# A change to a kernel

A Trainium2 kernel in raw Bass. Each change is traced through the code before it is run; then its result is given, and at the end why.

## The inputs

From the reference program:

~~~python
kernel_name = 'mk_early_fusion_d1_tok_img768_r4_259458'
~~~

The reference program's inputs, by name, type and shape:

~~~text
x: float32 [8, 3, 224, 224]
txt: float32 [8, 128, 192]
L0_tok_w: float32 [192, 768]
L0_tok_b: float32 [192]
L0_tok_cls_token: float32 [1, 1, 192]
L0_tok_pos_embedding: float32 [1, 730, 192]
L0_attn_W1: float32 [192, 384]
L0_attn_b1: float32 [384]
L0_attn_W2: float32 [192, 384]
L0_attn_b2: float32 [384]
L0_attn_conv_w: float32 [384, 1, 4]
L0_attn_conv_b: float32 [384]
L0_attn_Wf: float32 [384, 192]
L0_attn_bf: float32 [192]
L0_attn_A: float32 [384, 16]
L0_attn_WB: float32 [384, 16]
L0_attn_bB: float32 [16]
L0_attn_WC: float32 [384, 16]
L0_attn_bC: float32 [16]
L0_attn_WD: float32 [384, 384]
L0_attn_bD: float32 [384]
L0_attn_Dvec: float32 [384]
L0_ffn_phi: float32 [192, 64, 1]
L0_ffn_scale: float32 [1]
L0_ffn_w1: float32 [64, 192, 768]
L0_ffn_b1: float32 [64, 768]
L0_ffn_w2: float32 [64, 768, 192]
L0_ffn_b2: float32 [64, 192]
~~~

## The kernel

This version passes the check below. Parts that the changes do not touch are left out, as marked.

~~~python
from contextlib import ExitStack
import concourse.bass as bass
from concourse import mybir
F32 = mybir.dt.float32
F32R = mybir.dt.float32r
ALU = mybir.AluOpType
ACT = mybir.ActivationFunctionType
AX = mybir.AxisListType
B = 8
P = 128
D = 192
HALF = D // 2
HID = 384
CT = HID // P
TAPS = 4
GRID = 27
NPATCH = GRID * GRID
NIMG = NPATCH + 1
NTXT = 128
SEQ = NIMG + NTXT
BLOCKS = (GRID + 1) * GRID
CH = 3
TILES = 7
TOK = TILES * P
LASTP = NPATCH - 5 * P
CLS = 5 * P + LASTP
TXT0 = 6 * P
SPLIT = 430
LSPLIT = TOK // 2
EXP = 64
FF = 768
KJ = FF // P
GROUP = 8
NG = EXP // GROUP
PAIRS = GROUP // 2
# ... lines 36 to 42 stand in the diff
SEG = ((0, NIMG), (TXT0, TOK))
def now(x):
    return x() if callable(x) else x
def build(nc, xp, txt, wt, tb, cls, pos, w1, w2, chan, wf, bf, phi, scale, ew1, eb1, ew2, eb2, out):
    with ExitStack() as ctx:
        def sb(name, shape, dt=F32):
            return ctx.enter_context(nc.sbuf_tensor(name, shape, dt))
        def sem(name):
            return ctx.enter_context(nc.semaphore(name))
        H = sb("H", [P, B, TILES, D])
# ... lines 53 to 55 left out
        ident = sb("ident", [P, P])
# ... lines 57 to 59 left out
        stage_lo = nc.alloc_sbuf_tensor_at("stage_lo", [P, EARLY, UNIT], F32, offset=stage_lo_at)
        base = stage_lo_at + EARLY * UNIT * 4
        end = now(nc.sbuf_usable_end)
        def arena():
            at = [base]
            def take(name, shape, dt=F32):
                size = 4
                for n in shape[1:]:
                    size *= n
                t = nc.alloc_sbuf_tensor_at(name, shape, dt, offset=at[0])
# ... lines 70 to 104 stand in the diff
        sd1 = one("sd1", [P, TILES])
        rs1 = one("rs1", [P, TILES])
# ... lines 107 to 131 left out
        SEL = two("SEL", [P, 96])
        YS = two("YS", [P, PAIRS, 2 * D])
        YB = two("YB", [P, B, D])
        low_lo = nc.alloc_sbuf_tensor_at("low_lo", [P, EARLY, UNIT], F32R, offset=stage_lo_at)
        low_hi = nc.alloc_sbuf_tensor_at("low_hi", [P, SLOTS - EARLY, UNIT], F32R, offset=base)
        def stage(s):
            return stage_lo[:, s, :] if s < EARLY else stage_hi[:, s - EARLY, :]
        def low(s):
            return low_lo[:, s, :] if s < EARLY else low_hi[:, s - EARLY, :]
        PS = ctx.enter_context(nc.psum_tensor("PS", [P, 8, 512], F32))
        def bank(i):
            return PS[:, i, :]
        def slot(first, t):
            return PS[:, first + t // 2 % 2, (t % 2) * 256:(t % 2) * 256 + D]
# ... lines 146 to 160 stand in the diff
        xb_done = [sem("xb_done0"), sem("xb_done1")]
        xb_used = [sem("xb_used0"), sem("xb_used1")]
        le_ready, max_ready, exp_done, pad_done, rec_done, d_ready = (sem(n) for n in ("le_ready", "max_ready", "exp_done", "pad_done", "rec_done", "d_ready"))
# ... lines 164 to 180 stand in the diff
        def hold(eng, held):
            eng.sem_inc(held, 1)
        def load_w1(sp, s, e0):
            dst = stage(s).rearrange("p (k h) -> p k h", k=3)
            sp.dma_start(dst[:, 0:2, :], ew1[bass.ds(e0, 2), 0:P, :].rearrange("e d h -> d e h")).then_inc(staged[s], 16)
            sp.dma_start(dst[0:64, 2, :], ew1[bass.ds(e0, 1), P:D, :].rearrange("e d h -> (e d) h")).then_inc(staged[s], 16)
            sp.dma_start(dst[64:P, 2, :], ew1[bass.ds(e0 + 1, 1), P:D, :].rearrange("e d h -> (e d) h")).then_inc(staged[s], 16)
        def load_w2(sp, s, e0):
            dst = stage(s).rearrange("p (c e n) -> p c e n", c=3, e=2)
# ... lines 190 to 195 stand in the diff
                n_const = [0]
                def const(dst, src):
                    sp.dma_start(dst, src).then_inc(in_const, 16)
                    n_const[0] += 1
                def load_x(b):
# ... lines 201 to 208 stand in the diff
                sp.dma_start(TBb[:, :], tb.unsqueeze(0).broadcast_to([P, D])).then_inc(in_pos, 16)
                sp.dma_start(CB[0:LASTP, :], tb.unsqueeze(0).broadcast_to([LASTP, D])).then_inc(in_pos, 16)
                sp.dma_start(CB[LASTP:LASTP + 1, :], cls).then_inc(in_pos, 16)
                const(H[:, :, 6, :], txt.rearrange("b p d -> p b d"))
                const(W12[:, :, 0:HID], w1.rearrange("(s q) h -> q s h", s=2))
                const(W12[:, :, HID:2 * HID], w2.rearrange("(s q) h -> q s h", s=2))
                const(CHAN[:, :, :], chan)
                const(Wf[:, :, :], wf.rearrange("(c p) d -> p c d", p=P))
                const(BF[:, :], bf.unsqueeze(0).broadcast_to([P, D]))
                const(PHI[:, :, :], phi.rearrange("(s q) n o -> q s (n o)", s=2))
                const(SC[:, :], scale.unsqueeze(0).broadcast_to([HALF, 1]))
                const(b1T[:, :, :], eb1)
                const(b2e[:, :], eb2)
# ... lines 222 to 232 stand in the diff
                nc.gpsimd.memset(ident[:, :], 0.0).then_inc(id_ready, 1)
                nc.gpsimd.memset(A[:, :, 0:TAPS - 1], 0.0).then_inc(a_pad, 1)
                nc.gpsimd.memset(AG[:, :, CLS + 1:TXT0], 0.0).then_inc(a_pad, 1)
                pool.wait_ge(id_ready, 1)
                nc.gpsimd.affine_select(out=ident[:, :], in_=ident[:, :], compare_op=ALU.not_equal, fill=1.0,
                                        base=0, pattern=[[-1, P]], channel_multiplier=1).then_inc(id_ready, 1)
                nc.gpsimd.memset(ones[:, :], 1.0).then_inc(id_ready, 1)
                pool.wait_ge(in_const, N_CONST)
                def add_bf(b):
                    pool.wait_ge(norm1, b * TILES + TILES)
# ... lines 243 to 268 left out
            def _(pe):
                def embed(b):
                    pe.wait_ge(in_x, b * 16 + 16)
                    for t in range(6):
                        m = P if t < 5 else LASTP
                        if t % 2 == 0:
                            wait(pe, emb_used, b * 3 + t // 4)
                        for c in range(CH):
                            for r in range(2):
                                at = r * GRID + t * P
                                mm = nc.tensor.matmul(slot(E_BANK, t)[0:m], X[:, c, at:at + m], Wt[:, c, r, :],
# ... lines 280 to 295 stand in the diff
                        c, half = i // 2, i % 2
# ... lines 297 to 304 stand in the diff
                    for t in range(TILES):
                        if t % 2 == 0:
                            wait(pe, wf_used, b * 4 + (t // 2 - 1))
                        for c in range(CT):
                            mm = nc.tensor.matmul(slot(F_BANK, t), AG[:, c, t * P:(t + 1) * P], Wf[:, c, :],
                                                  start=(c == 0), stop=(c == CT - 1))
# ... lines 311 to 348 stand in the diff
                def inputs_turn(s):
                    pe.wait_ge(xs_ready, s * 2)
                    pe.wait_ge(xb_used[0], uses_inputs(s))
                    hold(pe, held_pe)
# ... lines 353 to 368 stand in the diff
                        norm2_rows(b)
                    mixer_in(b, 2, 4)
                    if before:
                        logits(b)
                    mixer_in(b, 4, 6)
# ... lines 374 to 388 stand in the diff
                with pe.Fori(1, B - 1) as b:
                    step(b, True, True)
# ... lines 391 to 394 left out
                softmax_turns(B)
                inputs(B)
                inputs_turn(B)
            @block.scalar
            def _(act):
# ... lines 400 to 419 stand in the diff
                        wait(act, conv_done, b * CT)
                    for i in range(first, last):
                        c, half = i // 2, i % 2
                        lo, hi = (0, SPLIT) if half == 0 else (SPLIT, SEQ)
                        act.wait_ge(w_done, b * 12 + (i + 1))
                        nc.scalar.activation(A[:, c, TAPS - 1 + lo:TAPS - 1 + hi], bank(W_BANK + i % 2)[:, 0:hi - lo], ACT.Identity,
                                             bias=CHAN[:, c, TAPS + 1:TAPS + 2]).then_inc(a_ready, 1)
                        act.wait_ge(a_ready, b * 6 + (i + 1))
                        act.sem_inc(w_used, 1)
# ... lines 429 to 432 left out
                def keep_g(b):
                    for c in range(CT):
                        bias = CHAN[:, c, TAPS + 2:TAPS + 3]
                        act.wait_ge(w_done, b * 12 + (6 + 2 * c + 1))
                        src = bank(W_BANK)
                        nc.scalar.activation(AG[:, c, CLS:CLS + 1], src[:, 0:1], ACT.Silu, bias=bias)
                        nc.scalar.activation(AG[:, c, 0:SPLIT - 1], src[:, 1:SPLIT], ACT.Silu, bias=bias).then_inc(w_used, 1)
                        act.wait_ge(w_done, b * 12 + (6 + 2 * c + 2))
                        src = bank(W_BANK + 1)
                        nc.scalar.activation(AG[:, c, SPLIT - 1:NPATCH], src[:, 0:NIMG - SPLIT], ACT.Silu, bias=bias)
                        nc.scalar.activation(AG[:, c, TXT0:TOK], src[:, NIMG - SPLIT:SEQ - SPLIT], ACT.Silu, bias=bias).then_inc(w_used, 1)
                        act.wait_ge(w_used, b * 12 + (6 + 2 * c + 2))
                        act.sem_inc(g_ready, 1)
                def silu_conv(b):
                    for c in range(CT):
                        act.wait_ge(conv_done, b * CT + (c + 1))
# ... lines 449 to 459 stand in the diff
                    act.sem_inc(xb_used[0], 1)
                def root2_(b):
                    act.wait_ge(var2, b * 2 + 2)
# ... lines 463 to 478 stand in the diff
                def dispatch_exp(s):
                    act.wait_ge(max_ready, s * 4)
                    for i, (lo, hi) in enumerate(SEG):
# ... lines 482 to 490 stand in the diff
                    if before:
                        keep_x2t(b)
                    keep_a(b, 2, 4)
# ... lines 494 to 508 stand in the diff
                    if after:
                        keep_xnt(b + 1)
# ... lines 511 to 521 left out
            def _(dve):
                def row(b, t):
# ... lines 524 to 530 stand in the diff
                    for q in range(3):
                        wait(dve, emb_used, b * 3 + q)
                        dve.wait_ge(emb_done, b * 3 + (q + 1))
                        if q < 2:
                            nc.vector.tensor_tensor(rows(b, q), both(E_BANK, q), PB[:, 2 * q:2 * q + 2, :], ALU.add).then_inc(emb_used, 1)
                        else:
# ... lines 537 to 542 stand in the diff
                    dve.wait_ge(stats1, b * TILES + TILES)
                    hold(dve, held_dve)
                    for t in range(TILES):
                        nc.vector.bn_aggr(mv1[:, t, :], st1[:, t, :]).then_inc(mean1, 1)
                    dve.wait_ge(mean1, b * TILES + TILES)
# ... lines 548 to 556 stand in the diff
                        wait(dve, ag_ready, b * 9 + (3 * c - 6))
                        cv = CV[:, c, :]
                        nc.vector.tensor_scalar(cv, A[:, c, 0:SEQ], CHAN[:, c, 0:1], None, ALU.mult).then_inc(tap_done, 1)
                        for k in range(1, TAPS):
# ... lines 561 to 567 stand in the diff
                            nc.vector.bn_stats(st2[:, t, :], row(b, t)).then_inc(stats2, 1)
                    for q in range(4):
                        wait(dve, wf_used, b * 4 + q)
                        dve.wait_ge(wf_done, b * 4 + (q + 1))
                        if q < 3:
                            nc.vector.tensor_tensor(rows(b, q), both(F_BANK, q), rows(b, q), ALU.add).then_inc(wf_used, 1)
                        else:
                            nc.vector.tensor_tensor(row(b, 6), slot(F_BANK, 6), row(b, 6), ALU.add).then_inc(wf_used, 1)
                        if q > 0:
                            stats(2 * q - 2, 2 * q - 1)
                    dve.wait_ge(wf_used, b * 4 + 4)
                    hold(dve, held_dve)
                    stats(6)
                    dve.wait_ge(stats2, b * TILES + TILES)
                    hold(dve, held_dve)
                    for t in range(TILES):
                        nc.vector.bn_aggr(mv2[:, t, :], st2[:, t, :]).then_inc(mean2, 1)
# ... lines 585 to 590 stand in the diff
                    nc.vector.tensor_tensor(nr2[:, :], sd2[:, 1, :], rs2[:, :], ALU.mult).then_inc(len2, 1)
                    dve.wait_ge(len2, b * 5 + 2)
                    nc.vector.tensor_scalar(nq2[:, :], nr2[:, :], EPS_L2, None, ALU.max).then_inc(len2, 1)
                    dve.wait_ge(len2, b * 5 + 3)
                    nc.vector.reciprocal(ri2[:, :], nq2[:, :]).then_inc(len2, 1)
# ... lines 596 to 602 stand in the diff
                def dispatch_max(s):
                    dve.wait_ge(le_ready, s * 2)
                    for i, (lo, hi) in enumerate(SEG):
                        nc.vector.reduce_max(mx2[EXP:P, i:i + 1], LE[EXP:P, lo:hi], AX.X).then_inc(max_ready, 1)
# ... lines 607 to 609 left out
                    nc.vector.tensor_scalar(nmx[EXP:P, :], mxa[EXP:P, :], -1.0, None, ALU.mult).then_inc(max_ready, 1)
                def dispatch_scale(s):
# ... lines 612 to 615 left out
                    dve.wait_ge(rec_done, s * 2)
# ... lines 617 to 623 stand in the diff
                    nc.vector.tensor_tensor(CS[:, :, :], src, rmx[:, :].unsqueeze(2).broadcast_to([P, TILES, EXP]), ALU.subtract).then_inc(cs_ready, 1)
                    dve.wait_ge(cs_ready, s * 1)
                    dve.sem_inc(xb_used[0], 1)
                def combine_sum(s):
                    dve.wait_ge(ce_ready, s * 1)
                    nc.vector.reduce_sum(rsm[:, :], CE[:, :, 0:EXP], AX.X).then_inc(rsum_done, 1)
# ... lines 630 to 636 stand in the diff
                def keep_xt(s):
                    dve.wait_ge(xb_done[0], uses_inputs(s) + 1)
                    nc.vector.tensor_copy(XT[:, :, bass.ds(s - 1, 1), :].rearrange("p h o n -> p h (o n)"),
                                          bank(X_BANK)[:, 0:2 * EXP].rearrange("p (h n) -> p h n", h=2)).then_inc(xb_used[0], 1)
                dve.wait_ge(in_pos, 6 * 16)
                nc.vector.tensor_tensor(PB[:, 0:5, :], PB[:, 0:5, :], TBb[:, :].unsqueeze(1).broadcast_to([P, 5, D]), ALU.add).then_inc(pos_ready, 1)
# ... lines 643 to 648 stand in the diff
                nc.vector.reciprocal(pn[:, :], pr[:, :]).then_inc(phi_rec, 1)
                dve.wait_ge(phi_rec, 1)
                nc.vector.tensor_scalar(pr[:, :], pn[:, :], SC[:, 0:1], None, ALU.mult).then_inc(phi_sc, 1)
                dve.wait_ge(phi_sc, 1)
# ... lines 653 to 674 stand in the diff
                with dve.Fori(1, B - 1) as b:
# ... lines 676 to 683 left out
        hi_done, lo_done, w_spent = sem("hi_done"), sem("lo_done"), sem("w_spent")
# ... lines 685 to 701 left out
        with nc.Block() as block:
            @block.sync
            def _(sp):
                def load(g, p, second):
                    k = unit_w2(g, p) if second else unit_w1(g, p)
                    wait(sp, w_spent, k * 3 - 21)
                    if second:
# ... lines 709 to 717 stand in the diff
                    for p in range(PAIRS):
                        load(g, p, False)
                        load(g, p, True)
                for p in range(PAIRS):
                    load(NG, p, True)
            @block.gpsimd
            def _(pool):
# ... lines 725 to 732 left out
                def send(g):
                    for p in range(PAIRS):
                        pool.wait_ge(ys_ready, g * PAIRS + (p + 1))
                        for k in range(2):
                            e = 2 * p + k
                            for r in range(2):
                                n = g * GROUP + e + EXP * r
                                dst = YB[n:n + 1, :, :]
# ... lines 741 to 746 left out
            def _(pe):
                def first(g, p):
# ... lines 749 to 752 left out
                    for c in range(3):
# ... lines 754 to 756 left out
                        for n in range(2):
                            cols = slice(n * HID, (n + 1) * HID)
                            for i, w in enumerate((WH[:, ring, cols], low(s)[:, c * CHUNK + n * HID:c * CHUNK + (n + 1) * HID])):
                                mm = nc.tensor.matmul(bank(H_BANK + n)[:, 0:HID], x, w,
                                                      start=(p == 0 and c == 0 and i == 0), stop=(p == PAIRS - 1 and c == 2 and i == 1))
                        mm.then_inc(w_spent, 1)
                def turn(g):
# ... lines 764 to 766 left out
                    for j in range(KJ):
                        at = (j % 3) * 96
                        mm = nc.tensor.matmul(bank(T_BANK + j // 3)[:, at:at + 96], hs[:, :, j], SEL[:, :], start=True, stop=True)
                        if j % 3 == 2:
                            mm.then_inc(t_done, 1)
                def second(g, p):
# ... lines 773 to 777 left out
                    for c in range(3):
                        pe.wait_ge(lo_done, k * 3 + (c + 1))
                        ring = (3 * s + c) % HIS
                        for j in range(2):
                            x = HH[:, 2 * c + j, :, :, :].rearrange("p e r b -> p (e r b)")
                            for i, w in enumerate((WH[:, ring, :], low(s)[:, c * CHUNK:(c + 1) * CHUNK])):
                                w = w.rearrange("p (e j d) -> p e j d", e=2, j=2)[:, :, j, :]
                                mm = nc.tensor.matmul(bank(Y_BANK + p % 2)[:, 0:2 * D], x, w,
# ... lines 786 to 841 left out
            def _(dve):
                def diagonal(g):
# ... lines 844 to 846 left out
                    for part in range(2):
                        for n, (r, s, k, at) in enumerate(((slice(0, P), 0, 0, 0), (slice(0, P), 0, 1, P + 16), (slice(0, 64), 1, 0, 2 * P), (slice(64, P), 1, 1, 2 * P + 16))):
                            src = x[r, s, :, :].rearrange("p b (q k) -> p q b k", k=2)[:, :, :, k]
# ... lines 850 to 959 left out
~~~

## The check

Each version is built for the chip and then run in the instruction-level simulator with its race detector on. The run must end, and the outputs must be finite and agree with the reference within bounds. A version can fail by a data race, a semaphore race, a deadlock, NaN or inf, wrong values, a read of memory that it has not written, or a refusal by the build. The simulator fills memory that was never written with NaN and refuses most reads of bytes that still belong to an earlier tile.

## Change 1, to the kernel above

~~~diff
--- before.py
+++ after.py
@@ -36,7 +36,10 @@
 UNIT = 3 * FF
 CHUNK = UNIT // 3
 SLOTS = 8
-EARLY = 3
+EARLY = 1
+SLOT_AFTER_EMBED = 2
+SLOT_AFTER_MIXER = 4
+SLOT_AFTER_CONV = 5
 HIS = 6
 EPS_LN = 1e-5
 EPS_L2 = 1e-12
@@ -70,35 +73,45 @@
                 at[0] += (size + 31) // 32 * 32
                 assert at[0] <= end, (name, at[0], end)
                 return t
+            take.at = at
             return take
         one = arena()
         X = one("X", [P, CH, BLOCKS])
         Wt = one("Wt", [P, CH, 2, D])
         PB = one("PB", [P, 6, D])
+        PHI = one("PHI", [HALF, 2, EXP])
+        assert one.at[0] >= base + SLOT_AFTER_EMBED * UNIT * 4
+        XNH = one("XNH", [HALF, 2, SEQ], F32R)
+        XNL = one("XNL", [HALF, 2, SEQ], F32R)
+        WLa = one.at[0]
         W12 = one("W12", [HALF, 2, 2 * HID])
+        W12L = nc.alloc_sbuf_tensor_at("W12L", [HALF, 2, 2 * HID], F32R, offset=WLa)
+        W12H = one("W12H", [HALF, 2, 2 * HID], F32R)
+        assert one.at[0] >= base + SLOT_AFTER_MIXER * UNIT * 4
+        A = one("A", [P, CT, TAPS - 1 + SEQ])
+        assert one.at[0] >= base + SLOT_AFTER_CONV * UNIT * 4
+        CV = one("CV", [P, CT, SEQ])
+        assert one.at[0] >= base + (SLOTS - EARLY) * UNIT * 4
         CHAN = one("CHAN", [P, CT, TAPS + 3])
         Wf = one("Wf", [P, CT, D])
         BF = one("BF", [P, D])
-        PHI = one("PHI", [HALF, 2, EXP])
         PHN = one("PHN", [HALF, 2, 2 * EXP])
         SC = one("SC", [HALF, 1])
         pn = one("pn", [HALF, EXP])
         pr = one("pr", [HALF, EXP])
         XN = one("XN", [P, TILES, D])
         XN2 = one("XN2", [P, TILES, D])
-        XNT = one("XNT", [HALF, 2, SEQ])
+        X2T = one("X2T", [HALF, 2, TOK])
         CB, TBb = XN[:, 0, :], XN[:, 1, :]
-        ones = XNT[:, 0, 0:HALF]
-        X2T = one("X2T", [HALF, 2, TOK])
+        ones = CV[0:HALF, 0, 0:HALF]
         PSQ = X2T[:, :, 0:EXP]
-        A = one("A", [P, CT, TAPS - 1 + SEQ])
-        CV = one("CV", [P, CT, SEQ])
         AG = one("AG", [P, CT, TOK])
         LE = one("LE", [P, TOK])
         DT = one("DT", [P, TILES, EXP])
         CS = one("CS", [P, TILES, EXP])
         CE = one("CE", [P, TILES, 2 * EXP])
         XS = one("XS", [EXP, 4 * EXP])
+        nm1 = one("nm1", [P, TILES])
         st1 = one("st1", [P, TILES, 6])
         mv1 = one("mv1", [P, TILES, 2])
         ve1 = one("ve1", [P, TILES])
@@ -146,15 +159,17 @@
         def both(first, q):
             return PS[:, first + q % 2, :].rearrange("p (t n) -> p t n", t=2)[:, :, 0:D]
         W_BANK, E_BANK, F_BANK, X_BANK = 0, 2, 4, 6
+        TURN1 = (E_BANK, E_BANK + 1, X_BANK, X_BANK + 1)
+        TURN2 = (F_BANK, F_BANK + 1, X_BANK, X_BANK + 1)
         H_BANK, T_BANK, Y_BANK, O_BANK = 0, 2, 4, 6
         in_const, in_pos, in_cls = sem("in_const"), sem("in_pos"), sem("in_cls")
-        in_x = sem("in_x")
+        in_x, in_wt, w12_hi, w12_lo = sem("in_x"), sem("in_wt"), sem("w12_hi"), sem("w12_lo")
         pos_ready, cls_ready, zeroed, id_ready, a_pad = (sem(n) for n in ("pos_ready", "cls_ready", "zeroed", "id_ready", "a_pad"))
         phi_sq, phi_sum, phi_root, phi_clip, phi_rec, phi_sc, phi_ready = (sem("phi" + n) for n in "abcdefg")
         emb_done, emb_used = sem("emb_done"), sem("emb_used")
         stats1, mean1, var1, root1, rstd1, norm1 = (sem(n) for n in ("stats1", "mean1", "var1", "root1", "rstd1", "norm1"))
         stats2, mean2, var2, root2, len2, norm2 = (sem(n) for n in ("stats2", "mean2", "var2", "root2", "len2", "norm2"))
-        xnt_ready, x2t_ready = sem("xnt_ready"), sem("x2t_ready")
+        turned, xnt_high, xnt_ready, x2t_ready = sem("turned"), sem("xnt_high"), sem("xnt_ready"), sem("x2t_ready")
         w_done, w_used, a_ready, g_ready = sem("w_done"), sem("w_used"), sem("a_ready"), sem("g_ready")
         tap_done, conv_done, silu_done, ag_ready = sem("tap_done"), sem("conv_done"), sem("silu_done"), sem("ag_ready")
         bf_added, wf_done, wf_used = sem("bf_added"), sem("wf_done"), sem("wf_used")
@@ -164,17 +179,21 @@
         rmax_done, dt_ready, cs_ready, ce_ready, rsum_done, xs_ready = (sem(n) for n in ("rmax_done", "dt_ready", "cs_ready", "ce_ready", "rsum_done", "xs_ready"))
         staged = [sem(f"staged{s}") for s in range(SLOTS)]
         held_pe, held_dve, held_pool = sem("held_pe"), sem("held_dve"), sem("held_pool")
-        PER_STEP = (9, 7)
+        PER_STEP = (7, 5)
         def uses(s, j):
             if isinstance(s, int) and s == B:
-                return 4 + PER_STEP[j] * (B - 1) - 2
-            return s * PER_STEP[j] + (4 - PER_STEP[j])
+                return 2 + PER_STEP[j] * (B - 1) - 1
+            return s * PER_STEP[j] + (2 - PER_STEP[j])
         def uses_norm1(b, j):
             if isinstance(b, int) and b < 2:
-                return 2 * b
-            return uses(b - 1, j) + (6 - j)
+                return b
+            return uses(b - 1, j) + (5 if j == 0 else 4)
+        def turns(b, norm):
+            if norm == 1:
+                return 2 * b if isinstance(b, int) and b < 2 else b * 4 - 2
+            return b * 4 + (4 if not isinstance(b, int) or b < B - 1 else 2)
         def uses_inputs(s):
-            return uses(s, 0) + (8 if not isinstance(s, int) or s < B - 1 else 6)
+            return uses(s, 0) + (6 if not isinstance(s, int) or s < B - 1 else 5)
         def wait(eng, s, n):
             if not isinstance(n, int) or n > 0:
                 eng.wait_ge(s, n)
@@ -190,6 +209,17 @@
             src = ew2[bass.ds(e0, 2), :, :].rearrange("e (p c j) d -> p c e (j d)", c=3, j=2)
             for c in range(3):
                 sp.dma_start(dst[:, c, :, :], src[:, c, :, :]).then_inc(staged[s], 16)
+        def turned_columns(q):
+            if q < 2:
+                return ((slice(1 + q * 256, 257 + q * 256), slice(0, 256)),)
+            if q == 2:
+                return ((slice(513, NIMG), slice(0, P + LASTP)), (slice(0, 1), slice(P + LASTP, P + LASTP + 1)))
+            return ((slice(NIMG, SEQ), slice(0, P)),)
+        def load_unit(sp, k):
+            if k < PAIRS or k % 2 == 0:
+                load_w1(sp, k, 2 * k if k < PAIRS else GROUP + k - PAIRS)
+            else:
+                load_w2(sp, k, k - PAIRS - 1)
         with nc.Block() as block:
             @block.sync
             def _(sp):
@@ -201,8 +231,8 @@
                     if not (isinstance(b, int) and b == 0):
                         sp.wait_ge(emb_done, b * 3)
                     sp.dma_start(X[:, :, :], xp[bass.ds(b, 1), :, :, :].rearrange("o p c n -> (o p) c n")).then_inc(in_x, 16)
+                sp.dma_start(Wt[:, :, :, :], wt).then_inc(in_wt, 16)
                 load_x(0)
-                const(Wt[:, :, :, :], wt)
                 sp.dma_start(PB[:, 0:5, :], pos[1:1 + 5 * P, :].rearrange("(t p) d -> p t d", p=P)).then_inc(in_pos, 16)
                 sp.dma_start(PB[0:LASTP, 5, :], pos[1 + 5 * P:NIMG, :]).then_inc(in_pos, 16)
                 sp.dma_start(PB[LASTP:LASTP + 1, 5, :], pos[0:1, :]).then_inc(in_pos, 16)
@@ -222,11 +252,23 @@
                 sp.wait_ge(pos_ready, 2)
                 sp.wait_ge(zeroed, 1)
                 sp.dma_start(H[LASTP:LASTP + 1, :, 5, :], PB[LASTP:LASTP + 1, 5, :].unsqueeze(1).broadcast_to([1, B, D])).then_inc(in_cls, 16)
-                for p in range(EARLY):
-                    load_w1(sp, p, 2 * p)
+                for k in range(EARLY):
+                    load_unit(sp, k)
                 with sp.Fori(1, B) as b:
                     load_x(b)
-            N_CONST = 11 * 16
+                sp.wait_ge(emb_used, B * 3)
+                for k in range(EARLY, EARLY + SLOT_AFTER_EMBED):
+                    load_unit(sp, k)
+                sp.wait_ge(w_done, B * 12)
+                for k in range(EARLY + SLOT_AFTER_EMBED, EARLY + SLOT_AFTER_MIXER):
+                    load_unit(sp, k)
+                sp.wait_ge(conv_done, B * CT)
+                for k in range(EARLY + SLOT_AFTER_MIXER, EARLY + SLOT_AFTER_CONV):
+                    load_unit(sp, k)
+                sp.wait_ge(ag_ready, B * CT * 3)
+                for k in range(EARLY + SLOT_AFTER_CONV, SLOTS):
+                    load_unit(sp, k)
+            N_CONST = 10 * 16
             @block.gpsimd
             def _(pool):
                 nc.gpsimd.memset(H[:, :, 5, :], 0.0).then_inc(zeroed, 1)
@@ -280,16 +322,16 @@
                                                       start=(c + r == 0), stop=(c == CH - 1 and r == 1))
                         if t % 2:
                             mm.then_inc(emb_done, 1)
-                def transposes(src, normed, count, n0):
+                def transposes(src, normed, count, banks, n0):
                     for q in range(4):
-                        j = q % 2
-                        wait(pe, xb_used[j], n0[j] + q // 2)
+                        if q >= 2:
+                            wait(pe, xb_used[q - 2], n0[q - 2])
                         for t in range(2 * q, min(2 * q + 2, TILES)):
                             pe.wait_ge(normed, count + t + 1)
                             for s in range(2):
                                 at = s * 256 + (t % 2) * P
-                                mm = nc.tensor.transpose(bank(X_BANK + j)[0:HALF, at:at + P], src[:, t, s * HALF:(s + 1) * HALF], ident[:, :])
-                        mm.then_inc(xb_done[j], 1)
+                                mm = nc.tensor.transpose(bank(banks[q])[0:HALF, at:at + P], src[:, t, s * HALF:(s + 1) * HALF], ident[:, :])
+                        mm.then_inc(turned if q < 2 else xb_done[q - 2], 1)
                 def mixer_in(b, first, last):
                     pe.wait_ge(xnt_ready, b * 5 + 5)
                     for i in range(first, last):
@@ -297,8 +339,9 @@
                         lo, hi = (0, SPLIT) if half == 0 else (SPLIT, SEQ)
                         wait(pe, w_used, b * 12 + (i - 1))
                         for s in range(2):
-                            mm = nc.tensor.matmul(bank(W_BANK + i % 2)[:, 0:hi - lo], W12[:, s, c * P:(c + 1) * P], XNT[:, s, lo:hi],
-                                                  start=(s == 0), stop=(s == 1))
+                            for k, (w, x) in enumerate(((W12H, XNH), (W12H, XNL), (W12L, XNH))):
+                                mm = nc.tensor.matmul(bank(W_BANK + i % 2)[:, 0:hi - lo], w[:, s, c * P:(c + 1) * P], x[:, s, lo:hi],
+                                                      start=(s + k == 0), stop=(s == 1 and k == 2))
                         mm.then_inc(w_done, 1)
                 def mixer_out(b):
                     pe.wait_ge(ag_ready, b * 9 + 9)
@@ -311,38 +354,38 @@
                         if t % 2 or t == TILES - 1:
                             mm.then_inc(wf_done, 1)
                 def norm2_rows(s):
-                    transposes(XN2, norm2, s * TILES - TILES, (uses(s, 0), uses(s, 1)))
+                    transposes(XN2, norm2, s * TILES - TILES, TURN2, (uses(s, 0), uses(s, 1)))
                 def logits(s):
                     pe.wait_ge(x2t_ready, s * 4)
                     for j in range(2):
-                        pe.wait_ge(xb_used[j], uses(s, j) + 2)
+                        pe.wait_ge(xb_used[j], uses(s, j) + 1)
                         for h in range(2):
                             mm = nc.tensor.matmul(bank(X_BANK + j)[:, 0:LSPLIT], PHN[:, h, :], X2T[:, h, j * LSPLIT:(j + 1) * LSPLIT],
                                                   start=(h == 0), stop=(h == 1))
                         mm.then_inc(xb_done[j], 1)
                 def logit_rows(s):
                     pe.wait_ge(le_ready, s * 2)
-                    pe.wait_ge(xb_used[0], uses(s, 0) + 3)
+                    pe.wait_ge(xb_used[0], uses(s, 0) + 2)
                     hold(pe, held_pe)
                     for t in range(TILES):
                         mm = nc.tensor.transpose(bank(X_BANK)[:, t * EXP:(t + 1) * EXP], LE[0:EXP, t * P:(t + 1) * P], ident[0:EXP, 0:EXP])
                     mm.then_inc(xb_done[0], 1)
                 def softmax_turns(s):
                     pe.wait_ge(d_ready, s * 1)
-                    pe.wait_ge(xb_used[1], uses(s, 1) + 3)
+                    pe.wait_ge(xb_used[1], uses(s, 1) + 2)
                     hold(pe, held_pe)
                     for t in range(TILES):
                         mm = nc.tensor.transpose(bank(X_BANK + 1)[:, t * EXP:(t + 1) * EXP], LE[EXP:P, t * P:(t + 1) * P], ident[EXP:P, EXP:P])
                     mm.then_inc(xb_done[1], 1)
                     pe.wait_ge(ce_ready, s * 1)
                     for j, tiles in ((0, range(0, 4)), (1, range(4, TILES))):
-                        pe.wait_ge(xb_used[j], uses(s, j) + 4)
+                        pe.wait_ge(xb_used[j], uses(s, j) + 3)
                         for t in tiles:
                             mm = nc.tensor.transpose(bank(X_BANK + j)[:, (t % 4) * P:(t % 4 + 1) * P], CE[:, t, :], ident[:, :])
                         mm.then_inc(xb_done[j], 1)
                 def inputs(s):
                     pe.wait_ge(dt_ready, s * 1)
-                    pe.wait_ge(xb_used[0], uses(s, 0) + 5)
+                    pe.wait_ge(xb_used[0], uses(s, 0) + 4)
                     for t in range(TILES):
                         mm = nc.tensor.matmul(bank(X_BANK)[0:EXP, 0:D], DT[:, t, :], XN2[:, t, :], start=(t == 0), stop=(t == TILES - 1))
                     mm.then_inc(xb_done[0], 1)
@@ -353,16 +396,18 @@
                     for h in range(2):
                         mm = nc.tensor.transpose(bank(X_BANK)[:, h * EXP:(h + 1) * EXP], XS[:, h * P:(h + 1) * P], ident[0:EXP, 0:EXP])
                     mm.then_inc(xb_done[0], 1)
+                pe.wait_ge(in_wt, 16)
+                embed(0)
                 pe.wait_ge(in_const, N_CONST)
                 pe.wait_ge(id_ready, 3)
                 pe.wait_ge(phi_sq, 1)
                 for s in range(2):
                     mm = nc.tensor.matmul(bank(W_BANK)[0:HALF, 0:EXP], ones[:, :], PSQ[:, s, :], start=(s == 0), stop=(s == 1))
                 mm.then_inc(phi_sum, 1)
-                embed(0)
-                transposes(XN, norm1, 0, (0, 0))
+                transposes(XN, norm1, 0, TURN1, (0, 0))
                 pe.wait_ge(phi_root, 1)
                 pe.wait_ge(phi_ready, 2)
+                pe.wait_ge(w12_lo, 1)
                 def step(b, before, after):
                     mixer_in(b, 0, 2)
                     if before:
@@ -374,15 +419,15 @@
                     if before:
                         logit_rows(b)
                     mixer_in(b, 6, 12)
-                    if before:
-                        softmax_turns(b)
                     if after:
                         embed(b + 1)
+                    if before:
+                        softmax_turns(b)
                     mixer_out(b)
                     if before:
                         inputs(b)
                     if after:
-                        transposes(XN, norm1, b * TILES + TILES, (uses_norm1(b + 1, 0), uses_norm1(b + 1, 1)))
+                        transposes(XN, norm1, b * TILES + TILES, TURN1, (uses_norm1(b + 1, 0), uses_norm1(b + 1, 1)))
                     if before:
                         inputs_turn(b)
                 step(0, False, True)
@@ -400,20 +445,20 @@
                 def root1_(b):
                     act.wait_ge(var1, b + 1)
                     nc.scalar.activation(sd1[:, :], ve1[:, :], ACT.Sqrt).then_inc(root1, 1)
+                def norm1_(b):
+                    act.wait_ge(rstd1, b * 2 + 2)
+                    for t in range(TILES):
+                        nc.scalar.activation(XN[:, t, :], H[:, bass.ds(b, 1), t, :].rearrange("p o d -> p (o d)"), ACT.Identity,
+                                             bias=nm1[:, t:t + 1], scale=rs1[:, t:t + 1]).then_inc(norm1, 1)
                 def keep_xnt(b):
                     for q in range(4):
-                        j = q % 2
-                        act.wait_ge(xb_done[j], uses_norm1(b, j) + (q // 2 + 1))
-                        src = bank(X_BANK + j)[0:HALF, :].rearrange("p (s n) -> p s n", s=2)
                         if q < 2:
-                            nc.scalar.activation(XNT[:, :, 1 + q * 256:1 + (q + 1) * 256], src, ACT.Identity).then_inc(xnt_ready, 1)
-                        elif q == 2:
-                            nc.scalar.activation(XNT[:, :, 513:NIMG], src[:, :, 0:P + LASTP], ACT.Identity).then_inc(xnt_ready, 1)
-                            nc.scalar.activation(XNT[:, :, 0:1], src[:, :, P + LASTP:P + LASTP + 1], ACT.Identity).then_inc(xnt_ready, 1)
+                            act.wait_ge(turned, turns(b, 1) + (q + 1))
                         else:
-                            nc.scalar.activation(XNT[:, :, NIMG:SEQ], src[:, :, 0:P], ACT.Identity).then_inc(xnt_ready, 1)
-                        act.wait_ge(xnt_ready, b * 5 + (q + 1 if q < 2 else q + 2))
-                        act.sem_inc(xb_used[j], 1)
+                            act.wait_ge(xb_done[q - 2], uses_norm1(b, q - 2) + 1)
+                        for dst, src in turned_columns(q):
+                            nc.scalar.activation(XNH[:, :, dst], bank(TURN1[q])[0:HALF, :].rearrange("p (s n) -> p s n", s=2)[:, :, src],
+                                                 ACT.Identity).then_inc(xnt_high, 1)
                 def keep_a(b, first, last):
                     if first == 0:
                         act.wait_ge(a_pad, 2)
@@ -449,11 +494,11 @@
                         nc.scalar.activation(CV[:, c, :], CV[:, c, :], ACT.Silu, bias=CHAN[:, c, TAPS:TAPS + 1]).then_inc(silu_done, 1)
                 def keep_combine(s):
                     for j, lo, hi in ((0, 0, 4 * P), (1, 4 * P, TOK)):
-                        act.wait_ge(xb_done[j], uses(s, j) + 5)
+                        act.wait_ge(xb_done[j], uses(s, j) + 4)
                         nc.scalar.activation(CTt[:, bass.ds(s - 1, 1), lo:hi].rearrange("p o n -> p (o n)"), bank(X_BANK + j)[:, 0:hi - lo],
                                              ACT.Identity).then_inc(xb_used[j], 1)
                 def keep_inputs(s):
-                    act.wait_ge(xb_done[0], uses(s, 0) + 6)
+                    act.wait_ge(xb_done[0], uses(s, 0) + 5)
                     nc.scalar.activation(XS[:, 0:D], bank(X_BANK)[0:EXP, 0:D], ACT.Identity).then_inc(xs_ready, 1)
                     nc.scalar.activation(XS[:, D:4 * EXP], bank(X_BANK)[0:EXP, P:D], ACT.Identity).then_inc(xs_ready, 1)
                     act.wait_ge(xs_ready, s * 2)
@@ -463,16 +508,19 @@
                     nc.scalar.activation(sd2[:, :, :], ve2[:, :, :], ACT.Sqrt).then_inc(root2, 1)
                 def keep_x2t(s):
                     for q in range(4):
-                        j = q % 2
                         cols = 256 if q < 3 else P
-                        act.wait_ge(xb_done[j], uses(s, j) + (q // 2 + 1))
-                        src = bank(X_BANK + j)[0:HALF, :].rearrange("p (s n) -> p s n", s=2)[:, :, 0:cols]
+                        if q < 2:
+                            act.wait_ge(turned, turns(s - 1, 2) + (q + 1))
+                        else:
+                            act.wait_ge(xb_done[q - 2], uses(s, q - 2) + 1)
+                        src = bank(TURN2[q])[0:HALF, :].rearrange("p (s n) -> p s n", s=2)[:, :, 0:cols]
                         nc.scalar.activation(X2T[:, :, q * 256:q * 256 + cols], src, ACT.Identity).then_inc(x2t_ready, 1)
-                        act.wait_ge(x2t_ready, s * 4 + (q - 3))
-                        act.sem_inc(xb_used[j], 1)
+                        if q >= 2:
+                            act.wait_ge(x2t_ready, s * 4 + (q - 3))
+                            act.sem_inc(xb_used[q - 2], 1)
                 def keep_logits(s):
                     for j in range(2):
-                        act.wait_ge(xb_done[j], uses(s, j) + 3)
+                        act.wait_ge(xb_done[j], uses(s, j) + 2)
                         nc.scalar.activation(LE[:, j * LSPLIT:(j + 1) * LSPLIT], bank(X_BANK + j)[:, 0:LSPLIT], ACT.Identity).then_inc(le_ready, 1)
                         act.wait_ge(le_ready, s * 2 + (j - 1))
                         act.sem_inc(xb_used[j], 1)
@@ -482,9 +530,11 @@
                         nc.scalar.activation(LE[EXP:P, lo:hi], LE[EXP:P, lo:hi], ACT.Exp, bias=nmx[EXP:P, :],
                                              accum_out=es[EXP:P, i:i + 1]).then_inc(exp_done, 1)
                 act.wait_ge(in_const, N_CONST)
+                nc.scalar.activation(W12H[:, :, :], W12[:, :, :], ACT.Identity).then_inc(w12_hi, 1)
                 act.wait_ge(phi_sum, 1)
                 nc.scalar.activation(pn[:, :], bank(W_BANK)[0:HALF, 0:EXP], ACT.Sqrt).then_inc(phi_root, 1)
                 root1_(0)
+                norm1_(0)
                 keep_xnt(0)
                 def step(b, before, after):
                     keep_a(b, 0, 2)
@@ -494,15 +544,17 @@
                     if before:
                         keep_logits(b)
                     keep_a(b, 4, 6)
+                    keep_g(b)
+                    silu_conv(b)
                     if before:
                         dispatch_exp(b)
                         combine_exp(b)
-                    keep_g(b)
-                    silu_conv(b)
+                    if after:
+                        root1_(b + 1)
                     if before:
                         keep_combine(b)
                     if after:
-                        root1_(b + 1)
+                        norm1_(b + 1)
                     root2_(b)
                     if before:
                         keep_inputs(b)
@@ -524,7 +576,7 @@
                     return H[:, bass.ds(b, 1), t, :].rearrange("p o d -> p (o d)")
                 def rows(b, q):
                     return H[:, bass.ds(b, 1), 2 * q:2 * q + 2, :].rearrange("p o t d -> p (o t) d")
-                def norm_in(b):
+                def norm_in(b, middle):
                     def stats(*tiles):
                         for t in tiles:
                             nc.vector.bn_stats(st1[:, t, :], row(b, t)).then_inc(stats1, 1)
@@ -537,6 +589,8 @@
                             nc.vector.tensor_tensor(row(b, 4), slot(E_BANK, 4), PB[:, 4, :], ALU.add)
                             nc.vector.tensor_tensor(row(b, 5)[0:LASTP], slot(E_BANK, 5)[0:LASTP], PB[0:LASTP, 5, :], ALU.add).then_inc(emb_used, 1)
                         stats(*((6,), (0, 1), (2, 3))[q])
+                        if q == 1 and middle:
+                            middle()
                     dve.wait_ge(emb_used, b * 3 + 3)
                     hold(dve, held_dve)
                     stats(4, 5)
@@ -548,9 +602,19 @@
                     nc.vector.tensor_scalar(ve1[:, :], mv1[:, :, 1], EPS_LN, None, ALU.add).then_inc(var1, 1)
                     dve.wait_ge(root1, b + 1)
                     nc.vector.reciprocal(rs1[:, :], sd1[:, :]).then_inc(rstd1, 1)
-                    dve.wait_ge(rstd1, b + 1)
-                    for t in range(TILES):
-                        nc.vector.tensor_scalar(XN[:, t, :], row(b, t), mv1[:, t, 0:1], rs1[:, t:t + 1], ALU.subtract, ALU.mult).then_inc(norm1, 1)
+                    dve.wait_ge(rstd1, b * 2 + 1)
+                    nc.vector.scalar_tensor_tensor(out=nm1[:, :], in0=mv1[:, :, 0], scalar=-1.0, in1=rs1[:, :], op0=ALU.mult, op1=ALU.mult).then_inc(rstd1, 1)
+                def keep_xnt(b):
+                    done = 0
+                    for q in range(4):
+                        for dst, src in turned_columns(q):
+                            done += 1
+                            dve.wait_ge(xnt_high, b * 5 + done)
+                            nc.vector.tensor_tensor(XNL[:, :, dst], bank(TURN1[q])[0:HALF, :].rearrange("p (s n) -> p s n", s=2)[:, :, src],
+                                                    XNH[:, :, dst].bitcast(F32), ALU.subtract).then_inc(xnt_ready, 1)
+                        if q >= 2:
+                            dve.wait_ge(xnt_ready, b * 5 + done)
+                            dve.sem_inc(xb_used[q - 2], 1)
                 def conv(b, channels):
                     for c in channels:
                         dve.wait_ge(a_ready, b * 6 + (2 * c + 2))
@@ -561,7 +625,7 @@
                             dve.wait_ge(tap_done, b * 9 + (3 * c + k))
                             mm = nc.vector.scalar_tensor_tensor(out=cv, in0=A[:, c, k:k + SEQ], scalar=CHAN[:, c, k:k + 1], in1=cv, op0=ALU.mult, op1=ALU.add)
                             mm.then_inc(tap_done if k < TAPS - 1 else conv_done, 1)
-                def norm_mid(b, before):
+                def norm_mid(b, before, after):
                     dve.wait_ge(bf_added, b + 1)
                     def stats(*tiles):
                         for t in tiles:
@@ -585,6 +649,8 @@
                     dve.wait_ge(mean2, b * TILES + TILES)
                     nc.vector.tensor_scalar(ve2[:, 0, :], mv2[:, :, 1], EPS_LN, None, ALU.add).then_inc(var2, 1)
                     nc.vector.tensor_scalar(ve2[:, 1, :], mv2[:, :, 1], float(D), None, ALU.mult).then_inc(var2, 1)
+                    if after:
+                        keep_xnt(b + 1)
                     dve.wait_ge(root2, b + 1)
                     nc.vector.reciprocal(rs2[:, :], sd2[:, 0, :]).then_inc(len2, 1)
                     dve.wait_ge(len2, b * 5 + 1)
@@ -596,7 +662,7 @@
                     dve.wait_ge(len2, b * 5 + 4)
                     nc.vector.tensor_tensor(sc2[:, :], rs2[:, :], ri2[:, :], ALU.mult).then_inc(len2, 1)
                     if before:
-                        dve.wait_ge(xb_done[0], uses(b, 0) + 6)
+                        dve.wait_ge(xb_done[0], uses(b, 0) + 5)
                     dve.wait_ge(len2, b * 5 + 5)
                     for t in range(TILES):
                         nc.vector.tensor_scalar(XN2[:, t, :], row(b, t), mv2[:, t, 0:1], sc2[:, t:t + 1], ALU.subtract, ALU.mult).then_inc(norm2, 1)
@@ -617,7 +683,7 @@
                     dve.wait_ge(pad_done, s * 1)
                     nc.vector.tensor_scalar(LE[EXP:P, :], LE[EXP:P, :], erec[EXP:P, :], None, ALU.mult).then_inc(d_ready, 1)
                 def combine_max(s):
-                    dve.wait_ge(xb_done[0], uses(s, 0) + 4)
+                    dve.wait_ge(xb_done[0], uses(s, 0) + 3)
                     src = bank(X_BANK)[:, 0:TILES * EXP].rearrange("p (t n) -> p t n", n=EXP)
                     nc.vector.reduce_max(rmx[:, :], src, AX.X).then_inc(rmax_done, 1)
                     dve.wait_ge(rmax_done, s * 1)
@@ -630,7 +696,7 @@
                     dve.wait_ge(rsum_done, s * 2 - 1)
                     nc.vector.reciprocal(RC[:, bass.ds(s - 1, 1), :].rearrange("p o t -> p (o t)"), rsm[:, :]).then_inc(rsum_done, 1)
                 def keep_dispatch(s):
-                    dve.wait_ge(xb_done[1], uses(s, 1) + 4)
+                    dve.wait_ge(xb_done[1], uses(s, 1) + 3)
                     nc.vector.tensor_copy(DT[:, :, :], bank(X_BANK + 1)[:, 0:TILES * EXP].rearrange("p (t n) -> p t n", n=EXP)).then_inc(dt_ready, 1)
                     dve.wait_ge(dt_ready, s * 1)
                     dve.sem_inc(xb_used[1], 1)
@@ -643,6 +709,9 @@
                 nc.vector.tensor_tensor(PB[0:LASTP + 1, 5, :], PB[0:LASTP + 1, 5, :], CB[0:LASTP + 1, :], ALU.add).then_inc(pos_ready, 1)
                 dve.wait_ge(in_const, N_CONST)
                 nc.vector.tensor_tensor(PSQ[:, :, :], PHI[:, :, :], PHI[:, :, :], ALU.mult).then_inc(phi_sq, 1)
+                dve.wait_ge(pos_ready, 2)
+                dve.wait_ge(in_cls, 16)
+                norm_in(0, None)
                 dve.wait_ge(phi_root, 1)
                 nc.vector.tensor_scalar(pr[:, :], pn[:, :], EPS_L2, None, ALU.max).then_inc(phi_clip, 1)
                 dve.wait_ge(phi_clip, 1)
@@ -653,22 +722,25 @@
                 for s in range(2):
                     nc.vector.tensor_tensor(PHN[:, s, :].rearrange("p (r n) -> p r n", r=2), PHI[:, s, :].unsqueeze(1).broadcast_to([HALF, 2, EXP]),
                                             pr[:, :].unsqueeze(1).broadcast_to([HALF, 2, EXP]), ALU.mult).then_inc(phi_ready, 1)
-                dve.wait_ge(pos_ready, 2)
-                dve.wait_ge(in_cls, 16)
-                norm_in(0)
+                dve.wait_ge(w12_hi, 1)
+                nc.vector.tensor_tensor(W12L[:, :, :], W12[:, :, :], W12H[:, :, :].bitcast(F32), ALU.subtract).then_inc(w12_lo, 1)
+                keep_xnt(0)
                 def step(b, before, after):
                     conv(b, (0, 1))
                     if before:
                         dispatch_max(b)
                         combine_max(b)
                     conv(b, (2,))
-                    if before:
+                    def scales():
                         dispatch_scale(b)
                         combine_sum(b)
+                    if after:
+                        norm_in(b + 1, scales if before else None)
+                    elif before:
+                        scales()
+                    if before:
                         keep_dispatch(b)
-                    if after:
-                        norm_in(b + 1)
-                    norm_mid(b, before)
+                    norm_mid(b, before, after)
                     if before:
                         keep_xt(b)
                 step(0, False, True)
@@ -709,9 +781,7 @@
                         load_w2(sp, slot_w2(g, p), g * GROUP + (2 * p - GROUP))
                     else:
                         load_w1(sp, slot_w1(g, p), g * GROUP + 2 * p)
-                for p in range(EARLY, PAIRS):
-                    load(0, p, False)
-                for p in range(PAIRS):
+                for p in range(PAIRS // 2, PAIRS):
                     load(1, p, False)
                     load(1, p, True)
                 with sp.Fori(2, NG) as g:
~~~

### Trace

1. Hunks in order.
- Constants: EARLY 3 to 1, plus SLOT_AFTER_*.
- Arena `one`: reordered. Adds XNH, XNL, W12H, nm1, and W12L over W12. `ones` moves into CV.
- Banks and semaphores: TURN1 = 2,3,6,7 and TURN2 = 4,5,6,7. Adds `in_wt`, `w12_hi`, `w12_lo`, `turned`, `xnt_high`.
- Counters: PER_STEP (7,5), `uses`, `uses_norm1`, `turns`, `uses_inputs`.
- Helpers and SP: `turned_columns`, `load_unit`, staged weight loads behind four waits, N_CONST 160.
- PE: `transposes` over four banks, three-term mixer matmul, `embed` ahead of `softmax_turns`.
- ACT: `norm1_`, high halves, later exp.
- DVE: `nm1`, low halves, `scales` inside `norm_in`.
- Block 2: loads start at unit 8.

2. Bytes from `base`, with a slot of 2304*4 = 9216.
- X 9088, Wt 4608, PB 4608 and PHI 512 end at 18816, against 18432.
- XNH and XNL, 6880 each, end at 32576. W12 6144 ends at 38720 and W12H at 44864, against 36864.
- A 10336 ends at 55200, against 46080. CV 10304 ends at 65504, against 64512.
- All four assertions hold. The added tensors take about 13 KB more than the removed XNT, while `base` falls by 18432, so the arena gains no pressure.

3. Do the early loads overwrite live data?
- Slots 1 and 2 (0..18432) hold X, Wt, PB and the PHI head. `sp.wait_ge(emb_used, B * 3)` = 24 follows every embed matmul and every DVE read of PB. The last PHI read comes earlier on DVE. The `in_cls` DMA that reads PB is waited for before `norm_in(0)`.
- Slots 3 and 4 (..36864) hold XNH, XNL and part of W12L. `w_done` 96 is the last mixer matmul, and matmuls complete in order.
- Slot 5 (..46080) holds W12H and the head of A. `conv_done` 24 comes after the last tap.
- Slots 6 and 7 hold A and CV. `ag_ready` 72 is the last gating product by the printed count of 9 per batch; the gating lines themselves are left out.

4. Is unit content right?
- k=4 loads w1 at expert 8, which is unit (1,0). k=5 loads w2 at 0, matching `g * GROUP + (2 * p - GROUP)`. k=6 loads w1 at 10, and k=7 loads w2 at 2.
- The later loop then begins at p=2, unit 8, whose wait is `8*3-21` = 3, meaning unit 0 is spent. Each unit posts 48 on its slot's semaphore. The slot functions are left out, but the printed sequence is consistent with a ring of eight.

5. Use counts on bank 6 per step: norm2 turn, logits, logit rows, combine, inputs, norm1 turn, inputs turn = 7. Bank 7: norm2, logits, dispatch, combine, norm1 = 5.
- Before s=1 both banks have had 2 uses (batches 0 and 1), and `uses(1, j)` = 2.
- s=7 gives 44 and 32. The last step lacks the norm1 turn, so `uses(8)` = 50 and 36, as computed.
- `uses_inputs` is +6 in the loop and +5 for s=7 and 8. The waits +1, +2, +3, +4, +5 agree with this order.

6. `turned`: batches 0 and 1 leave 4. Norm2 of s=1 goes 4 to 6, and `turns(0,2)` = 4. Norm1 of batch 2 goes 6 to 8, and `turns(2,1)` = 6. For s=7 the value is 28, and for s=8 `turns(7,2)` = 30. Only PE increments it.

7. Banks 2..5 have no `xb_used` wait for q<2.
- Norm1 turns into banks 2 and 3 wait on `norm1`, which follows the DVE reads of the embedding.
- The next `embed` into them is behind `xnt_ready, b * 5 + 5` in `mixer_in`, which DVE raises after its own read. That read in turn waited for ACT's `xnt_high`.
- Norm2 turns into 4 and 5 wait on `norm2`, after the `wf_used` reads. `mixer_out` overwrites them after `logits` waited `x2t_ready, s * 4`.

8. Write-after-read hazards.
- XNH for b+1 is written after `turned`, which PE raises behind all of `mixer_in(b)`.
- XNL is behind `xnt_high`.
- XN is rewritten by ACT after `keep_xnt` saw all four turns.
- rs1 and nm1 are rewritten after `root1`, which ACT raises behind the previous `norm1_`.
- Row data in H changes only in `add_bf`, which waits on `norm1`.
- `ones` in CV is read before `phi_sum`. The first conv follows `a_ready`, then `w_done`, then PE order.

9. Does startup cycle?
- PE `embed(0)` needs `in_wt`, `in_x` and `emb_used` 1. DVE reaches `norm_in(0)` after PSQ.
- ACT waits `phi_sum`, which PE gives after the embed, and then does `root1_(0)`. DVE continues to phi, W12L and `keep_xnt(0)`. PE waits `w12_lo` last.
- The constants number ten without Wt, so 160 is right.

10. Does the steady step cycle?
- DVE in `norm_in` after q=1 waits for the exp results. ACT reaches those after `silu_conv`, whose `conv_done` is already given.
- PE `embed(b+1)` needs only `emb_used`, then meets `d_ready`. DVE then needs `root1`, which ACT gives before `keep_combine`.
- `keep_dispatch` frees bank 7, then combine turns, `keep_combine` and `norm1_` follow. `root2_` needs `mixer_out`, which precedes `inputs` on PE.
- The norm1 turn q=2 needs `keep_inputs`, which waits for `inputs`. DVE's `keep_xnt` sits after `var2`. No cycle appears. The order of the Pool step is left out.

11. Operands. XNH, XNL, W12H and W12L are written as F32R by ACT or DVE and read as F32R by PE, as `low` is in block 2. Widths are 430 and 428. The DVE subtraction has one PSUM input. W12L is an elementwise in-place write after `w12_hi`. The three products drop only low times low, so precision stays near fp32.

12. Do ACT and DVE share a bank? For q=2, `turned_columns` yields two pieces of bank 6. DVE may start piece 3 at `xnt_high` b*5+3 while ACT reads the one-column piece 4 from the same bank. Nothing orders the two. The Trainium skill's PSUM page counts simultaneous reads by ScalarE and VectorE of one bank and quadrant as a collision on the chip. Both accesses are reads, however, so no bytes change. Whether the detector counts such a pair cannot be settled from the printed lines.

13. Weighing. Counters, aliases, slots and queue orders all close. The riskiest new access is that pair of reads of bank 6. DVE's `sem_inc(xb_used[q - 2], 1)` behind both reads closes it against writes, though not against the other read. An ordinary race check needs a write. The forecast is a pass, with a PSUM bank conflict as the main alternative.

Verdict before the run: it passes the check (chance of passing: 66 in 100).

### Result

The version failed with a data race.

~~~text
PsumBankConflict: PSUM bank conflict (core 0): DVE READ(PS) and the earlier Activation READ(PS) both use PSUM bank 6, partitions 0-31, and nothing orders them: the earlier instruction is Activation instruction #14 and engine DVE is only synchronized with Activation instructions through #13.
Prior Instruction I-1165 : ACT Activation out=[dt.float32r@XNH_54_set:[[1716, 96], [858, 2]]] in=[dt.float32@PS_set+3289:[[4096, 96], [256, 2]], 0, 1, 0] func=ActivationFunctionType.Identity  update:S[xnt_high]++1
Current Instruction I-1698 : DVE TensorTensor wait:S[xnt_high]>=3 out=[dt.float32r@XNL_55_set+513:[[1716, 96], [858, 2], [1, 217]]] in=[dt.float32@PS_set+3072:[[4096, 96], [256, 2], [1, 217]], dt.float32@XNH_54_set+513:[[1716, 96], [858, 2], [1, 217]]] op=AluOpType.subtract  update:S[xnt_ready]++1
~~~

## Trying a fix

Step 12 found this: DVE's first q=2 piece (I-1698) waits only for `xnt_high` 3, while ACT's one-column piece (I-1165, `PS_set+3289`) still reads bank 6. DVE must wait for count `b*5+4`, after which ACT has left the bank.

~~~diff
--- before.py
+++ after.py
@@ -610,5 +610,5 @@
                         for dst, src in turned_columns(q):
                             done += 1
-                            dve.wait_ge(xnt_high, b * 5 + done)
+                            dve.wait_ge(xnt_high, b * 5 + (4 if q == 2 else done))
                             nc.vector.tensor_tensor(XNL[:, :, dst], bank(TURN1[q])[0:HALF, :].rearrange("p (s n) -> p s n", s=2)[:, :, src],
                                                     XNH[:, :, dst].bitcast(F32), ALU.subtract).then_inc(xnt_ready, 1)
~~~

Both bank 6 pieces now follow ACT's fourth increment; q=0, 1 and 3 have one ACT read each, already counted by `done`. ACT raises counts 3 and 4 back to back, without waiting for DVE between them, so no cycle is added, and no count or space total changes. The run stopped in the first batch, so a hidden fault in the steady loop, its left-out Pool part or the late weight loads is the remaining risk. Chance of passing: 77 in 100.

The patched version passed the check.

The run confirms that the later wait orders the two reads of bank 6 and that no second fault was hidden behind them in the simulator; the patched version was not run on a chip. The patch cures the fault with one changed wait count. It gives up only the overlap of the first q == 2 subtraction with ACT's one-column read, and that overlap was the fault. The waits for q of 0, 1 and 3 are unchanged.

## Why change 1 failed

The deciding rule counts a read against a read: ScalarE and VectorE need an order on one bank and quadrant even when neither writes. The PSUM page of the Trainium skill measured such pairs raising `PSUM_COLLISION`, with colliding readers mostly getting wrong data, so a chip would be harmed whenever the two reads overlap. Before the change ACT alone read the norm1 turns, and `xb_used` gave each bank back to PE.

The trace in hindsight. Step 12 found the exact pair and then let it go. It argued that "Both accesses are reads, however, so no bytes change", and step 13 added "An ordinary race check needs a write". Both were assumed. The same PSUM page that step 12 cites says that colliding readers mostly get wrong data, and the result files the bank conflict as a data race. Step 13 was right that `dve.sem_inc(xb_used[q - 2], 1)` closes the bank against writes and not against the other read, but it gave that open read too little weight.

The printed code sufficed: one `done += 1` and wait per piece on DVE, two pieces for q == 2, one bank.

A smaller slip is in step 3: slot 5 starts at 36864 while W12L ends at 38720, so it also covers the tail of W12L. The wait for `w_done` 96 before it already protects those bytes. Slot 3 likewise covers the tail of PHI, 18432 to 18816, whose last read is DVE's at startup. Step 8 says that row data in H changes only in `add_bf`, but `norm_in` and `norm_mid` write rows of H as well. `norm_in(b + 1)` writes its rows before their `norm1` reads, and `norm_mid` first waits on `bf_added`, whose increment stands in left-out lines, so the slip did not change the forecast. Step 10 says that `embed(b + 1)` needs only `emb_used`, but it also waits on `in_x`. SP gives that load after `emb_done`, which PE has already raised for batch b, so no cycle follows. The use counts of step 5 and the `turned` counts of step 6 hold.

To carry over. When a change gives a PSUM bank a second reading engine, check that its reads are ordered, before or after, against every read the first engine makes of that bank and quadrant, not only against the piece whose result it needs. Two reads by ScalarE and VectorE of one bank and quadrant need an order as much as a read and a write do.
